# Two residual graph layers, one hyperbolic and one degree-normalised, over one adjacency

A Trainium2 kernel in raw Bass, and a series of changes to it. Each change is traced through the code, then its result is given.

Each engine runs its own program, and all ordering is by explicit semaphores. A head over `NB` = 4 blocks forms the layer-norm, the product with `W0` and the hyperbolic operand `v_cat`, with the scalar engine summing squares in `sq2` and exchanging norms with the vector engine through `cols`. The adjacency is then streamed twice in chunks through four `raw` slots; the scalar engine copies each chunk into `hi`, the vector engine writes the remainder into `lo`, and the tensor engine accumulates both in `num`. The chunk loop runs in pairs of row groups, and `epilogue_step` spreads the previous pair's normalisation, residual and second-layer operand over the chunks `k`. On the scalar engine `act_chain` counts the finished norm loops of the head, the norm loop of `k == 3` and the `Relu` loop of `k == 7`, and its thresholds in `epilogue_step` start from `chain0`.

## The reference

~~~python
import numpy as np
import jax
import jax.numpy as jnp
def _softmax(x, axis=-1):
    return jax.nn.softmax(x, axis=axis)
def _gelu(x):
    return jax.nn.gelu(x, approximate=True)
def _silu(x):
    return jax.nn.silu(x)
def _sigmoid(x):
    return jax.nn.sigmoid(x)
def _layernorm(x, axis=-1, eps=1e-05):
    m = jnp.mean(x, axis=axis, keepdims=True)
    v = jnp.var(x, axis=axis, keepdims=True)
    return (x - m) / jnp.sqrt(v + eps)
def _scatter_add(tgt, idx, src, axis=0):
    return tgt.at[idx].add(src)
def _segment_sum(src, seg, n):
    return jax.ops.segment_sum(src, seg, n)
kernel_name = 'mk_adj_preln_d2_adj_r2_13609b'
def setup_inputs(seed: int=0):
    np.random.seed(seed)
    _w = jnp.asarray
    def _rec_inputs():
        import jax
        import jax.numpy as jnp
        _gk = jax.random.key(seed)
        x = -6.503e-05 + 0.07158 * jax.random.normal(jax.random.fold_in(_gk, 1), (8192, 128), jnp.float32)
        _w = (1.0 + jnp.arange(8192, dtype=jnp.float32)) ** (-0.5)
        _w = _w / _w.mean()
        _pij = jnp.clip(0.000244141 * _w[:, None] * _w[None, :], 0.0, 1.0)
        _a = jax.random.uniform(jax.random.fold_in(_gk, 2), (8192, 8192)) < _pij
        _a = jnp.logical_or(_a, jnp.eye(8192, dtype=bool))
        _af = _a.astype(jnp.float32)
        _af = _af / jnp.maximum(_af.sum(-1, keepdims=True), 1.0)
        adj = _af
        return (x, adj)
    x, adj = _rec_inputs()
    def _L0_gnn_setup():
        import jax, jax.numpy as jnp
        import numpy as np
        EPS = 1e-05
        MIN_NORM = 1e-15
        def _norm(x):
            return jnp.maximum(jnp.linalg.norm(x, axis=-1, keepdims=True), MIN_NORM)
        def _artanh(x):
            return jnp.arctanh(jnp.clip(x, -1.0 + EPS, 1.0 - EPS))
        def expmap0(u):
            un = _norm(u)
            return jnp.tanh(un) * u / un
        def logmap0(y):
            yn = _norm(y)
            return _artanh(yn) * y / yn
        def mobius_matvec(W, x):
            mx = x @ W
            xn = _norm(x)
            mxn = _norm(mx)
            res = jnp.tanh(mxn / xn * _artanh(xn)) * mx / mxn
            zero = jnp.all(mx == 0.0, axis=-1, keepdims=True)
            return jnp.where(zero, 0.0, res)
        def mobius_scalar_mul(r, x):
            xn = _norm(x)
            return jnp.tanh(r * _artanh(xn)) * x / xn
        def _clamp_abs(x, eps=1e-10):
            return jnp.where(x >= 0.0, jnp.maximum(x, eps), jnp.minimum(x, -eps))
        key = jax.random.key(seed)
        k1, k2, k3 = jax.random.split(key, 3)
        N, D_IN, D_OUT = (4096, 128, 128)
        AVG_DEG = 64.0
        v = 0.1 * jax.random.normal(k1, (N, D_IN), dtype=jnp.float32)
        X = expmap0(v)
        mask = (jax.random.uniform(k2, (N, N)) < AVG_DEG / N).astype(jnp.float32)
        mask = mask + jnp.eye(N, dtype=jnp.float32)
        A_hat = mask / mask.sum(-1, keepdims=True)
        W = jax.random.uniform(k3, (D_IN, D_OUT), dtype=jnp.float32)
        return {'X': X, 'A_hat': A_hat, 'W': W}
    _L0_gnn_all = _L0_gnn_setup()
    _L0_gnn_in = {k: v for k, v in _L0_gnn_all.items() if k in ('W',)}
    del _L0_gnn_all
    def _L1_gnn_setup():
        import jax, jax.numpy as jnp
        import numpy as np
        N = 4096
        D_IN = 128
        D_OUT = 128
        key = jax.random.key(seed)
        k1, k2, k3, k4 = jax.random.split(key, 4)
        x = jax.random.normal(k1, (N, D_IN), dtype=jnp.float32)
        adj = jax.random.uniform(k2, (N, N), dtype=jnp.float32)
        bound = 1.0 / np.sqrt(D_IN)
        W = jax.random.uniform(k3, (D_OUT, D_IN), minval=-bound, maxval=bound, dtype=jnp.float32)
        b = jax.random.uniform(k4, (D_OUT,), minval=-bound, maxval=bound, dtype=jnp.float32)
        return {'x': x, 'adj': adj, 'W': W, 'b': b}
    _L1_gnn_all = _L1_gnn_setup()
    _L1_gnn_in = {k: v for k, v in _L1_gnn_all.items() if k in ('W', 'b')}
    del _L1_gnn_all
    return {'x': x, 'adj': adj, 'L0_gnn_W': _L0_gnn_in['W'], 'L1_gnn_W': _L1_gnn_in['W'], 'L1_gnn_b': _L1_gnn_in['b']}
def reference(x, adj, L0_gnn_W, L1_gnn_W, L1_gnn_b):
    import jax
    import jax.numpy as jnp
    def _L0_gnn_ref(X, A_hat, W):
        import jax, jax.numpy as jnp
        import numpy as np
        EPS = 1e-05
        MIN_NORM = 1e-15
        def _norm(x):
            return jnp.maximum(jnp.linalg.norm(x, axis=-1, keepdims=True), MIN_NORM)
        def _artanh(x):
            return jnp.arctanh(jnp.clip(x, -1.0 + EPS, 1.0 - EPS))
        def expmap0(u):
            un = _norm(u)
            return jnp.tanh(un) * u / un
        def logmap0(y):
            yn = _norm(y)
            return _artanh(yn) * y / yn
        def mobius_matvec(W, x):
            mx = x @ W
            xn = _norm(x)
            mxn = _norm(mx)
            res = jnp.tanh(mxn / xn * _artanh(xn)) * mx / mxn
            zero = jnp.all(mx == 0.0, axis=-1, keepdims=True)
            return jnp.where(zero, 0.0, res)
        def mobius_scalar_mul(r, x):
            xn = _norm(x)
            return jnp.tanh(r * _artanh(xn)) * x / xn
        def _clamp_abs(x, eps=1e-10):
            return jnp.where(x >= 0.0, jnp.maximum(x, eps), jnp.minimum(x, -eps))
        XW = mobius_matvec(W, X)
        sq = jnp.sum(XW * XW, axis=-1, keepdims=True)
        gamma = 2.0 / jnp.maximum(1.0 - sq, EPS)
        nominator = A_hat @ (gamma * XW)
        denominator = _clamp_abs(A_hat @ (gamma - 1.0))
        two_mean = nominator / denominator
        m = mobius_scalar_mul(0.5, two_mean)
        r = A_hat.sum(-1, keepdims=True)
        AXW = mobius_scalar_mul(r, m)
        return expmap0(jax.nn.relu(logmap0(AXW)))
    def _L1_gnn_ref(x, adj, W, b):
        import jax, jax.numpy as jnp
        import numpy as np
        N = 4096
        D_IN = 128
        D_OUT = 128
        rowsum = adj.sum(axis=1)
        d_inv_sqrt = jnp.power(rowsum, -0.5)
        d_inv_sqrt = jnp.where(jnp.isinf(d_inv_sqrt), 0.0, d_inv_sqrt)
        adj_norm = d_inv_sqrt[:, None] * adj * d_inv_sqrt[None, :]
        h = adj_norm @ x
        return h @ W.T + b
    h = jnp.maximum(_layernorm(x, axis=-1), 0.0)
    x = x + _L0_gnn_ref(h, adj, L0_gnn_W)
    h = jnp.maximum(_layernorm(x, axis=-1), 0.0)
    x = x + _L1_gnn_ref(h, adj, L1_gnn_W, L1_gnn_b)
    return x
_drawn_inputs = setup_inputs
def setup_inputs(seed=0):
    import zlib
    import numpy as np
    out = dict(_drawn_inputs(seed))
    spreads = {}
    factors = {}
    for name, (base, spread) in spreads.items():
        noise = np.random.default_rng([zlib.crc32(name.encode()), seed]).standard_normal(out[name].shape)
        drawn = base * np.exp(spread * noise) if base else spread * noise
        out[name] = jnp.asarray(drawn.astype(out[name].dtype))
    for name, factor in factors.items():
        out[name] = (out[name] * factor).astype(out[name].dtype)
    return out
~~~

## The kernel

This version passes the check below.

~~~python
from contextlib import ExitStack
import numpy as np
import concourse.bass as bass
from concourse import mybir
F32 = mybir.dt.float32
F32R = mybir.dt.float32r
U32 = mybir.dt.uint32
ALU = mybir.AluOpType
ACT = mybir.ActivationFunctionType
P = 128
D = 128
NT = 64
N = P * NT
Q = 4
G = NT // Q
CJ = NT // Q
CHUNK = Q * Q * P
CHUNKS = G * CJ
PAIRS = G // 2
PC = 2 * CJ
PT = 2 * Q
RAW = 4
VW = D + 2
PB = 16
NB = NT // PB
LN_EPS = 1e-5
MIN_NORM = 1e-15
ONE = float(np.float32(1.0 - 1e-5))
CLIP = float(np.arctanh(np.float64(np.float32(ONE))))
def build_program(nc, x, adj, W0, W1T, b1, ident_in, out):
    with ExitStack() as ctx:
        def sb(name, shape, dt=F32):
            return ctx.enter_context(nc.sbuf_tensor(name, shape, dt))
        def sem(name):
            return ctx.enter_context(nc.semaphore(name))
        x_sb = sb("x_sb", [P, NT, D])
        z_sb = sb("z_sb", [P, NT, D])
        v_cat = sb("v_cat", [P, NT, 2 * VW], F32R)
        v_l1 = v_cat[:].rearrange("p t c -> p (t c)")[:, 0:NT * 2 * D].rearrange("p (t c) -> p t c", t=NT)
        raw = sb("raw", [P, RAW, CHUNK])
        hi = sb("hi", [P, 2, CHUNK], F32R)
        lo = sb("lo", [P, 2, CHUNK], F32R)
        featT = sb("featT", [P, 2, Q * P])
        num_lo = sb("num_lo", [P, Q, VW])
        dr = sb("dr", [P, NT, 2])
        w0_sb = sb("w0_sb", [P, D])
        w1t_sb = sb("w1t_sb", [P, D])
        b_sb = sb("b_sb", [P, D])
        ident = sb("ident", [P, P])
        squares = sb("squares", [P, PT, D], mybir.dt.bfloat16)
        held = sb("held", [P, 1])
        dinv = sb("dinv", [P, NT])
        bn6 = sb("bn6", [P, PB, 6])
        mv = sb("mv", [P, 2, PB, 2])
        rstd = sb("rstd", [P, 2, PB])
        sq2 = sb("sq2", [P, 2, 2, PB])
        cols = sb("cols", [P, 24, 2 * PB])
        num = ctx.enter_context(nc.psum_tensor("num", [P, 8, 512], F32))
        x_landed = [sem(f"x_landed{b}") for b in range(NB)]
        consts_landed = sem("consts_landed")
        slot_landed = [sem(f"slot_landed{s}") for s in range(RAW)]
        hi_ready = sem("hi_ready")
        lo_ready = sem("lo_ready")
        chunk_used = sem("chunk_used")
        banks_free = sem("banks_free")
        dve_chain = sem("dve_chain")
        act_chain = sem("act_chain")
        ones_set = sem("ones_set")
        var_ready = sem("var_ready")
        std_ready = sem("std_ready")
        h_ready = sem("h_ready")
        hT_ps = sem("hT_ps")
        hT_ready = sem("hT_ready")
        mx_ready = sem("mx_ready")
        sums_ready = sem("sums_ready")
        norms_ready = sem("norms_ready")
        ln_in = sem("ln_in")
        ln_out = sem("ln_out")
        th_in = sem("th_in")
        th_out = sem("th_out")
        v_ready = sem("v_ready")
        vhi_ready = sem("vhi_ready")
        vlo_ready = sem("vlo_ready")
        numlo_ready = sem("numlo_ready")
        n_norm = sem("n_norm")
        e_ln_in = sem("e_ln_in")
        e_ln_out = sem("e_ln_out")
        u_scale = sem("u_scale")
        u_norm = sem("u_norm")
        e_th_in = sem("e_th_in")
        e_th_out = sem("e_th_out")
        x1_var = sem("x1_var")
        x1_std = sem("x1_std")
        v1_scale = sem("v1_scale")
        v1_ready = sem("v1_ready")
        x1b_ready = sem("x1b_ready")
        v2hi_ready = sem("v2hi_ready")
        v2lo_ready = sem("v2lo_ready")
        agg_ready = sem("agg_ready")
        lin_ready = sem("lin_ready")
        out_ready = sem("out_ready")
        stored = sem("stored")
        x_dram = x.rearrange("(p t) d -> p t d", t=NT)
        out_dram = out.rearrange("(p t) d -> p t d", t=NT)
        block = ctx.enter_context(nc.Block())
        @block.sync
        def _(sp):
            sp.dma_start(x_sb[:, 0:PB, :], x_dram[:, 0:PB, :]).then_inc(x_landed[0], 16)
            for dst, src in ((ident, ident_in), (w0_sb, W0), (w1t_sb, W1T)):
                sp.dma_start(dst[:], src).then_inc(consts_landed, 16)
            sp.dma_start(b_sb[:], b1.rearrange("(o d) -> o d", o=1).to_broadcast([P, D])).then_inc(consts_landed, 16)
            for b in range(1, NB):
                sp.dma_start(x_sb[:, b * PB:(b + 1) * PB, :], x_dram[:, b * PB:(b + 1) * PB, :]).then_inc(x_landed[b], 16)
            def load(c, slot):
                sp.dma_start(raw[:, slot, :], adj[bass.ds(c * P, P), :]).then_inc(slot_landed[slot], 16)
            def store(g):
                sp.wait_ge(out_ready, g + 1)
                sp.dma_start(out_dram[:, bass.ds(g * Q, Q), :], x_sb[:, bass.ds(g * Q, Q), :]).then_inc(stored, 16)
            for s in range(RAW):
                load(s, s)
            with sp.Fori(1, CHUNKS // RAW) as u:
                for s in range(RAW):
                    sp.wait_ge(lo_ready, u * RAW + (s - RAW + 1))
                    load(u * RAW + s, s)
            def pair(p):
                first = isinstance(p, int)
                for k in range(PC):
                    sp.wait_ge(lo_ready, p * PC + (CHUNKS + k - RAW + 1))
                    load(p * PC + k, k % RAW)
                    if k == 10 and not first:
                        store(p * 2 + (-1))
                    if k == 26:
                        store(p * 2)
            pair(0)
            with sp.Fori(1, PAIRS) as p:
                pair(p)
            store(G - 1)
            sp.wait_ge(stored, 16 * G)
        @block.gpsimd
        def _(pool):
            nc.gpsimd.memset(v_cat[:, :, D + 1:D + 2].bitcast(F32), 1.0).then_inc(ones_set, 1)
            nc.gpsimd.memset(v_cat[:, :, VW + D + 1:VW + D + 2].bitcast(F32), 0.0).then_inc(ones_set, 1)
            pool.wait_ge(consts_landed, 64)
            def residual(p):
                pool.wait_ge(v1_ready, p + 1)
                xs = x_sb[:, bass.ds(p * PT, PT), :]
                bias = b_sb[:].rearrange("p (o d) -> p o d", o=1).to_broadcast([P, PT, D])
                nc.gpsimd.tensor_tensor(xs, xs, bias, ALU.add).then_inc(x1b_ready, 1)
            with pool.Fori(0, PAIRS) as p:
                residual(p)
        @block.scalar
        def _(act):
            def std(b):
                act.wait_ge(var_ready, b + 1)
                nc.scalar.activation(rstd[:, b % 2, :], rstd[:, b % 2, :], ACT.Sqrt).then_inc(std_ready, 1)
            def h_norms(b):
                act.wait_ge(h_ready, b + 1)
                for i in range(PB):
                    ins = nc.scalar.activation(lo[:, 0, i * D:(i + 1) * D], z_sb[:, b * PB + i, :], ACT.Square,
                                               accum_out=sq2[:, b % 2, 0, i:i + 1])
                ins.then_inc(act_chain, 1)
            def move_hT(b):
                for q in range(b * Q, b * Q + Q):
                    act.wait_ge(hT_ps, q + 1)
                    if q >= 2:
                        act.wait_ge(mx_ready, q - 1)
                    nc.scalar.activation(featT[:, q % 2, :], num[:, 6 + q % 2, :], ACT.Copy).then_inc(hT_ready, 1)
            def mx_norms(b):
                act.wait_ge(mx_ready, b * Q + Q)
                act.wait_ge(act_chain, 2 * b + 1)
                for i in range(PB):
                    q = b * Q + i // Q
                    ins = nc.scalar.activation(lo[:, 1, i * D:(i + 1) * D], num[:, q % 6, (i % Q) * D:(i % Q + 1) * D], ACT.Square,
                                               accum_out=sq2[:, b % 2, 1, i:i + 1])
                ins.then_inc(act_chain, 1)
                act.wait_ge(act_chain, 2 * b + 2)
                nc.scalar.activation(cols[:, 0, :], sq2[:, b % 2, :, :].rearrange("p a b -> p (a b)"), ACT.Sqrt).then_inc(norms_ready, 1)
            for b in range(NB):
                std(b)
                h_norms(b)
                move_hT(b)
                mx_norms(b)
                act.wait_ge(ln_in, b + 1)
                nc.scalar.activation(cols[:, 5, 0:PB], cols[:, 4, 0:PB], ACT.Ln).then_inc(ln_out, 1)
                act.wait_ge(th_in, b + 1)
                nc.scalar.activation(cols[:, 12, 0:PB], cols[:, 11, 0:PB], ACT.Tanh).then_inc(th_out, 1)
                act.wait_ge(v_ready, b + 1)
                act.wait_ge(ones_set, 2)
                nc.scalar.activation(v_cat[:, b * PB:(b + 1) * PB, 0:D], z_sb[:, b * PB:(b + 1) * PB, :], ACT.Copy)
                nc.scalar.activation(v_cat[:, b * PB:(b + 1) * PB, D], cols[:, 15, 0:PB], ACT.Copy).then_inc(vhi_ready, 1)
            chain0 = 2 * NB
            def split_hi(p, k, done):
                c0 = done + k
                act.wait_ge(slot_landed[k % RAW], p * (PC // RAW * 16) + (16 * (c0 // RAW) + 16))
                if not (isinstance(p, int) and c0 < 2):
                    act.wait_ge(chunk_used, p * PC + (c0 - 1))
                nc.scalar.activation(hi[:, k % 2, :], raw[:, k % RAW, :], ACT.Copy).then_inc(hi_ready, 1)
            def take_num_lo(g, par):
                act.wait_ge(chunk_used, g * CJ + CJ)
                act.wait_ge(banks_free, g + 2)
                nc.scalar.activation(num_lo[:], num[:, 4 * par:4 * par + 4, VW:2 * VW], ACT.Copy).then_inc(numlo_ready, 1)
            def tile_norms(t0, base):
                for i in range(PT):
                    ins = nc.scalar.activation(squares[:, i, :], z_sb[:, bass.ds(t0 + i, 1), :].rearrange("p a b -> p (a b)"), ACT.Square,
                                               accum_out=sq2[:, 0, base, i:i + 1])
                return ins
            def wait_holder():
                nc.scalar.activation(held[:], cols[:, 13, 0:1], ACT.Copy)
            def epilogue_step(k, p):
                t0 = p * PT + (-PT)
                if k == 2:
                    take_num_lo(p * 2 + (-1), 1)
                if k == 3:
                    act.wait_ge(banks_free, p * 2 + 2)
                    tile_norms(t0, 0).then_inc(act_chain, 1)
                    act.wait_ge(act_chain, p * 2 + (chain0 - 1))
                    nc.scalar.activation(cols[:, 0, 0:PT], sq2[:, 0, 0, 0:PT], ACT.Sqrt).then_inc(n_norm, 1)
                if k == 5:
                    act.wait_ge(e_ln_in, p)
                    nc.scalar.activation(cols[:, 5, 0:PT], cols[:, 4, 0:PT], ACT.Ln).then_inc(e_ln_out, 1)
                if k == 7:
                    act.wait_ge(u_scale, p)
                    wait_holder()
                    for i in range(PT):
                        zt = z_sb[:, bass.ds(t0 + i, 1), :].rearrange("p a b -> p (a b)")
                        ins = nc.scalar.activation(zt, zt, ACT.Relu, scale=cols[:, 13, i:i + 1])
                    ins.then_inc(act_chain, 1)
                if k == 8:
                    act.wait_ge(act_chain, p * 2 + chain0)
                    wait_holder()
                    tile_norms(t0, 1).then_inc(u_norm, 1)
                    act.wait_ge(u_norm, p * 2 + (-1))
                    nc.scalar.activation(cols[:, 0, 0:PT], sq2[:, 0, 1, 0:PT], ACT.Sqrt).then_inc(u_norm, 1)
                if k == 9:
                    act.wait_ge(e_th_in, p)
                    nc.scalar.activation(cols[:, 12, 0:PT], cols[:, 11, 0:PT], ACT.Tanh).then_inc(e_th_out, 1)
                if k == 11:
                    act.wait_ge(x1_var, p)
                    nc.scalar.activation(cols[:, 16, 0:2 * PT], cols[:, 16, 0:2 * PT], ACT.Sqrt).then_inc(x1_std, 1)
                if k == 12:
                    act.wait_ge(v1_scale, p)
                    wait_holder()
                    for i in range(PT):
                        zt = z_sb[:, bass.ds(t0 + i, 1), :].rearrange("p a b -> p (a b)")
                        xt = x_sb[:, bass.ds(t0 + i, 1), :].rearrange("p a b -> p (a b)")
                        ins = nc.scalar.activation(zt, xt, ACT.Relu, scale=cols[:, 18, i:i + 1], bias=cols[:, 19, i:i + 1])
                    ins.then_inc(v1_ready, 1)
            def pair0(p):
                first = isinstance(p, int)
                for k in range(PC):
                    split_hi(p, k, 0)
                    if not first:
                        epilogue_step(k, p)
                    if k == CJ + 2:
                        take_num_lo(p * 2, 0)
            pair0(0)
            with act.Fori(1, PAIRS) as p:
                pair0(p)
            def split_v_hi(b):
                act.wait_ge(chunk_used, CHUNKS)
                act.wait_ge(v1_ready, 2 * b + 2)
                nc.scalar.activation(v_l1[:, b * PB:(b + 1) * PB, 0:D], z_sb[:, b * PB:(b + 1) * PB, :], ACT.Copy).then_inc(v2hi_ready, 1)
            def take_agg(g, par):
                act.wait_ge(chunk_used, g * CJ + (CHUNKS + CJ))
                if not (isinstance(g, int) and g < 1):
                    act.wait_ge(lin_ready, g)
                nc.scalar.activation(featT[:, par, :], num[:, par, :], ACT.Copy).then_inc(agg_ready, 1)
            def pair1(p):
                first = isinstance(p, int)
                for k in range(PC):
                    split_hi(p, k, CHUNKS)
                    if first:
                        epilogue_step(k, PAIRS)
                        if k < CJ and k % Q == 1:
                            split_v_hi(k // Q)
                    elif k == 2:
                        take_agg(p * 2 + (-1), 1)
                    if k == CJ + 2:
                        take_agg(p * 2, 0)
            pair1(0)
            with act.Fori(1, PAIRS) as p:
                pair1(p)
            take_agg(G - 1, 1)
        @block.vector
        def _(dve):
            count = [0]
            def link(ins, base=0):
                count[0] += 1
                ins.then_inc(dve_chain, 1)
                dve.wait_ge(dve_chain, base + count[0])
            V = nc.vector
            def artanh_before_ln(z, n, base):
                link(V.tensor_scalar(cols[:, 2, 0:n], z, -1.0, 1.0, ALU.mult, ALU.add), base)
                link(V.reciprocal(cols[:, 3, 0:n], cols[:, 2, 0:n]), base)
                return V.scalar_tensor_tensor(out=cols[:, 4, 0:n], in0=z, scalar=1.0, in1=cols[:, 3, 0:n],
                                              op0=ALU.add, op1=ALU.mult)
            def artanh_series(z, n, base):
                w, s = cols[:, 6, 0:n], cols[:, 7, 0:n]
                V.tensor_scalar(cols[:, 8, 0:n], z, 0.1, None, ALU.is_lt)
                link(V.tensor_tensor(w, z, z, ALU.mult), base)
                link(V.tensor_scalar(s, w, 1.0 / 9, None, ALU.mult), base)
                for c in (1.0 / 7, 1.0 / 5, 1.0 / 3):
                    link(V.scalar_tensor_tensor(out=s, in0=s, scalar=c, in1=w, op0=ALU.add, op1=ALU.mult), base)
                link(V.scalar_tensor_tensor(out=s, in0=s, scalar=1.0, in1=z, op0=ALU.add, op1=ALU.mult), base)
            def artanh_after_ln(n, base, between=lambda: None):
                a = cols[:, 9, 0:n]
                link(V.tensor_scalar(a, cols[:, 5, 0:n], 0.5, None, ALU.mult), base)
                between()
                link(V.copy_predicated(a, cols[:, 8, 0:n].bitcast(U32), cols[:, 7, 0:n]), base)
                return a
            def stats(b):
                dve.wait_ge(x_landed[b], 16)
                for i in range(PB):
                    ins = V.bn_stats(bn6[:, i, :], x_sb[:, b * PB + i, :])
                link(ins)
                for i in range(PB):
                    ins = V.bn_aggr(mv[:, b % 2, i, :], bn6[:, i, :])
                link(ins)
                V.tensor_scalar(rstd[:, b % 2, :], mv[:, b % 2, :, 1], LN_EPS, None, ALU.add).then_inc(var_ready, 1)
            def h_of(b):
                dve.wait_ge(std_ready, b + 1)
                link(V.reciprocal(rstd[:, b % 2, :], rstd[:, b % 2, :]))
                for i in range(PB):
                    ins = V.tensor_scalar(z_sb[:, b * PB + i, :], x_sb[:, b * PB + i, :], mv[:, b % 2, i, 0:1],
                                          rstd[:, b % 2, i:i + 1], ALU.subtract, ALU.mult)
                link(ins)
                zb = z_sb[:, b * PB:(b + 1) * PB, :]
                V.tensor_scalar(zb, zb, 0.0, None, ALU.max).then_inc(h_ready, 1)
            def operand(b):
                n = PB
                dve.wait_ge(norms_ready, b + 1)
                norms = cols[:, 1, :]
                link(V.tensor_scalar(norms, cols[:, 0, :], MIN_NORM, None, ALU.max))
                z = cols[:, 10, 0:n]
                link(V.tensor_scalar(z, norms[:, 0:n], ONE, None, ALU.min))
                artanh_before_ln(z, n, 0).then_inc(ln_in, 1)
                artanh_series(z, n, 0)
                rn = cols[:, 14, :]
                link(V.reciprocal(rn, norms))
                w = cols[:, 11, 0:n]
                link(V.tensor_tensor(w, norms[:, n:2 * n], rn[:, 0:n], ALU.mult))
                dve.wait_ge(ln_out, b + 1)
                a = artanh_after_ln(n, 0)
                V.tensor_tensor(w, w, a, ALU.mult).then_inc(th_in, 1)
                dve.wait_ge(th_out, b + 1)
                c, s, gm = cols[:, 13, 0:n], cols[:, 16, 0:n], cols[:, 17, 0:n]
                link(V.tensor_tensor(c, cols[:, 12, 0:n], rn[:, n:2 * n], ALU.mult))
                link(V.tensor_tensor(s, c, cols[:, 0, n:2 * n], ALU.mult))
                link(V.tensor_tensor(s, s, s, ALU.mult))
                link(V.tensor_scalar(s, s, -1.0, 1.0, ALU.mult, ALU.add))
                link(V.tensor_scalar(s, s, LN_EPS, None, ALU.max))
                link(V.reciprocal(gm, s))
                link(V.scalar_tensor_tensor(out=c, in0=gm, scalar=2.0, in1=c, op0=ALU.mult, op1=ALU.mult))
                V.tensor_scalar(cols[:, 15, 0:n], gm, 2.0, -1.0, ALU.mult, ALU.add)
                for i in range(Q):
                    q = b * Q + i
                    zq = z_sb[:, q * Q:(q + 1) * Q, :]
                    mx = num[:, q % 6, :].rearrange("p (a b) -> p a b", a=Q)
                    cb = cols[:, 13, i * Q:(i + 1) * Q].rearrange("p (a o) -> p a o", o=1).to_broadcast([P, Q, D])
                    ins = V.tensor_tensor(zq, mx, cb, ALU.mult)
                ins.then_inc(v_ready, 1)
                dve.wait_ge(vhi_ready, b + 1)
                vb = v_cat[:, b * PB:(b + 1) * PB, :]
                V.tensor_tensor(vb[:, :, VW:VW + D], z_sb[:, b * PB:(b + 1) * PB, :], vb[:, :, 0:D].bitcast(F32), ALU.subtract)
                V.tensor_tensor(vb[:, :, VW + D], cols[:, 15, 0:n], vb[:, :, D].bitcast(F32), ALU.subtract).then_inc(vlo_ready, 1)
            stats(0)
            h_of(0)
            for b in range(NB):
                if b + 1 < NB:
                    stats(b + 1)
                operand(b)
                if b + 1 < NB:
                    h_of(b + 1)
            dve.wait_ge(vlo_ready, NB)
            V.memset(cols[:, 20, 0:1], 0.0).then_inc(banks_free, 2)
            chain0 = count[0]
            def split_lo(p, k, done):
                dve.wait_ge(hi_ready, p * PC + (done + k + 1))
                V.tensor_tensor(lo[:, k % 2, :], raw[:, k % RAW, :], hi[:, k % 2, :].bitcast(F32), ALU.subtract).then_inc(lo_ready, 1)
            def take_num(g, par):
                dve.wait_ge(numlo_ready, g + 1)
                bank = num[:, 4 * par:4 * par + 4, :]
                V.tensor_tensor(z_sb[:, bass.ds(g * Q, Q), :], bank[:, :, 0:D], num_lo[:, :, 0:D], ALU.add)
                V.tensor_tensor(dr[:, bass.ds(g * Q, Q), :], bank[:, :, D:VW], num_lo[:, :, D:VW], ALU.add).then_inc(banks_free, 1)
            LINKS = 31
            def epilogue_step(k, p):
                n = PT
                base = p * LINKS + (chain0 - LINKS)
                t0 = p * PT + (-PT)
                den = dr[:, bass.ds(t0, n), 0:1].rearrange("p a b -> p (a b)")
                r = dr[:, bass.ds(t0, n), 1:2].rearrange("p a b -> p (a b)")
                z, tn, inv, w = cols[:, 10, 0:n], cols[:, 1, 0:n], cols[:, 14, 0:n], cols[:, 11, 0:n]
                if k == 2:
                    count[0] = 0
                    take_num(p * 2 + (-1), 1)
                if k == 3:
                    dve.wait_ge(banks_free, p * 2 + 2)
                    ge, lt = cols[:, 15, 0:n], cols[:, 16, 0:n]
                    V.tensor_scalar(ge, den, 0.0, None, ALU.is_ge)
                    link(V.tensor_scalar(lt, den, 0.0, None, ALU.is_lt), base)
                    V.scalar_tensor_tensor(out=ge, in0=den, scalar=1e-10, in1=ge, op0=ALU.max, op1=ALU.mult)
                    link(V.scalar_tensor_tensor(out=lt, in0=den, scalar=-1e-10, in1=lt, op0=ALU.min, op1=ALU.mult), base)
                    link(V.tensor_tensor(inv, ge, lt, ALU.add), base)
                    link(V.reciprocal(inv, inv), base)
                if k == 4:
                    dve.wait_ge(n_norm, p)
                    link(V.scalar_tensor_tensor(out=tn, in0=inv, scalar=-1.0, in1=inv, op0=ALU.mult, op1=ALU.max), base)
                    link(V.tensor_tensor(tn, tn, cols[:, 0, 0:n], ALU.mult), base)
                    link(V.tensor_scalar(tn, tn, MIN_NORM, None, ALU.max), base)
                    link(V.tensor_scalar(z, tn, ONE, None, ALU.min), base)
                    artanh_before_ln(z, n, base).then_inc(e_ln_in, 1)
                if k == 5:
                    artanh_series(z, n, base)
                    link(V.reciprocal(tn, tn), base)
                    link(V.tensor_tensor(inv, inv, tn, ALU.mult), base)
                if k == 6:
                    dve.wait_ge(e_ln_out, p)
                    a = artanh_after_ln(n, base, lambda: V.tensor_scalar(w, r, 0.5, None, ALU.mult))
                    link(V.tensor_tensor(w, w, a, ALU.mult), base)
                    link(V.tensor_scalar(w, w, CLIP, -CLIP, ALU.min, ALU.max), base)
                    V.tensor_tensor(cols[:, 13, 0:n], w, inv, ALU.mult).then_inc(u_scale, 1)
                if k == 8:
                    dve.wait_ge(u_norm, p * 2)
                    V.tensor_scalar(w, cols[:, 0, 0:n], MIN_NORM, None, ALU.max).then_inc(e_th_in, 1)
                if k == 9:
                    dve.wait_ge(e_th_in, p)
                    link(V.reciprocal(cols[:, 15, 0:n], w), base)
                    dve.wait_ge(e_th_out, p)
                    link(V.tensor_tensor(cols[:, 15, 0:n], cols[:, 15, 0:n], cols[:, 12, 0:n], ALU.mult), base)
                    for i in range(n):
                        xt = x_sb[:, bass.ds(t0 + i, 1), :].rearrange("p a b -> p (a b)")
                        zt = z_sb[:, bass.ds(t0 + i, 1), :].rearrange("p a b -> p (a b)")
                        ins = V.scalar_tensor_tensor(out=xt, in0=zt, scalar=cols[:, 15, i:i + 1], in1=xt, op0=ALU.mult, op1=ALU.add)
                    link(ins, base)
                if k == 10:
                    for i in range(n):
                        ins = V.bn_stats(bn6[:, i, :], x_sb[:, bass.ds(t0 + i, 1), :].rearrange("p a b -> p (a b)"))
                    link(ins, base)
                    zero = cols[:, 15, 0:n]
                    V.tensor_scalar(zero, r, 0.0, None, ALU.is_equal)
                    for i in range(n):
                        ins = V.bn_aggr(mv[:, 0, i, :], bn6[:, i, :])
                    link(ins, base)
                    V.tensor_scalar(cols[:, 16, 0:n], mv[:, 0, 0:n, 1], LN_EPS, None, ALU.add)
                    link(V.tensor_tensor(cols[:, 16, n:2 * n], r, zero, ALU.add), base)
                    V.tensor_scalar(cols[:, 17, 0:n], zero, -1.0, 1.0, ALU.mult, ALU.add).then_inc(x1_var, 1)
                if k == 11:
                    dve.wait_ge(x1_std, p)
                    link(V.reciprocal(cols[:, 16, 0:2 * n], cols[:, 16, 0:2 * n]), base)
                    dt = dinv[:, bass.ds(t0, n)]
                    link(V.tensor_tensor(dt, cols[:, 16, n:2 * n], cols[:, 17, 0:n], ALU.mult), base)
                    link(V.tensor_tensor(cols[:, 18, 0:n], cols[:, 16, 0:n], dt, ALU.mult), base)
                    V.scalar_tensor_tensor(out=cols[:, 19, 0:n], in0=mv[:, 0, 0:n, 0], scalar=-1.0, in1=cols[:, 18, 0:n],
                                           op0=ALU.mult, op1=ALU.mult).then_inc(v1_scale, 1)
                    assert count[0] == LINKS
            def pair0(p):
                first = isinstance(p, int)
                for k in range(PC):
                    split_lo(p, k, 0)
                    if not first:
                        epilogue_step(k, p)
                    if k == CJ + 2:
                        take_num(p * 2, 0)
            pair0(0)
            with dve.Fori(1, PAIRS) as p:
                pair0(p)
            def split_v_lo(b):
                dve.wait_ge(v2hi_ready, b + 1)
                vb = v_l1[:, b * PB:(b + 1) * PB, :]
                V.tensor_tensor(vb[:, :, D:2 * D], z_sb[:, b * PB:(b + 1) * PB, :], vb[:, :, 0:D].bitcast(F32), ALU.subtract).then_inc(v2lo_ready, 1)
            def output(g, par):
                dve.wait_ge(lin_ready, g + 1)
                for q in range(Q):
                    xt = x_sb[:, bass.ds(g * Q + q, 1), :].rearrange("p a b -> p (a b)")
                    ins = V.scalar_tensor_tensor(out=xt, in0=num[:, 2 + par, q * D:(q + 1) * D], scalar=dinv[:, bass.ds(g * Q + q, 1)],
                                                 in1=xt, op0=ALU.mult, op1=ALU.add)
                ins.then_inc(out_ready, 1)
            def pair1(p):
                first = isinstance(p, int)
                for k in range(PC):
                    split_lo(p, k, CHUNKS)
                    if first:
                        epilogue_step(k, PAIRS)
                        if k < CJ and k % Q == 1:
                            split_v_lo(k // Q)
                        if k == CJ:
                            dve.wait_ge(x1b_ready, PAIRS)
                    elif k == 4:
                        output(p * 2 + (-1), 1)
                    if k == CJ + 4:
                        output(p * 2, 0)
            pair1(0)
            with dve.Fori(1, PAIRS) as p:
                pair1(p)
            output(G - 1, 1)
        @block.tensor
        def _(pe):
            pe.wait_ge(consts_landed, 64)
            for q in range(G):
                b = q // Q
                pe.wait_ge(h_ready, b + 1)
                if q >= 2:
                    pe.wait_ge(hT_ready, q - 1)
                for i in range(Q):
                    ins = nc.tensor.transpose(num[:, 6 + q % 2, i * P:(i + 1) * P], z_sb[:, q * Q + i, :], ident[:])
                ins.then_inc(hT_ps, 1)
                pe.wait_ge(hT_ready, q + 1)
                if q >= 6:
                    pe.wait_ge(v_ready, (q - 6) // Q + 1)
                for i in range(Q):
                    ins = nc.tensor.matmul(num[:, q % 6, i * D:(i + 1) * D], featT[:, q % 2, i * P:(i + 1) * P], w0_sb[:], start=True, stop=True)
                ins.then_inc(mx_ready, 1)
            pe.wait_ge(vlo_ready, NB)
            def chunk0(par, s, quad, value, first, last):
                pe.wait_ge(lo_ready, value)
                for jq in range(Q):
                    v = v_cat[:, bass.ds(quad * Q + jq, 1), :].rearrange("p a b -> p (a b)")
                    for q in range(Q):
                        at = slice((jq * Q + q) * P, (jq * Q + q + 1) * P)
                        nc.tensor.matmul(num[:, 4 * par + q, 0:2 * VW], hi[:, s, at], v, start=first and jq == 0, stop=False, skip_group_check=True)
                        ins = nc.tensor.matmul(num[:, 4 * par + q, 0:VW], lo[:, s, at], v[:, 0:VW], start=False, stop=last and jq == Q - 1, skip_group_check=True)
                ins.then_inc(chunk_used, 1)
            with pe.Fori(0, PAIRS) as p:
                for par in range(2):
                    pe.wait_ge(banks_free, p * 2 + (par + 1))
                    for s in range(2):
                        chunk0(par, s, s, p * PC + (par * CJ + s + 1), s == 0, False)
                    with pe.Fori(1, CJ // 2) as u:
                        for s in range(2):
                            chunk0(par, s, u * 2 + s, p * PC + u * 2 + (par * CJ + s + 1), False, False)
            def linear(g, par):
                pe.wait_ge(agg_ready, g + 1)
                if not (isinstance(g, int) and g < 1):
                    pe.wait_ge(out_ready, g)
                for q in range(Q):
                    ins = nc.tensor.matmul(num[:, 2 + par, q * D:(q + 1) * D], featT[:, par, q * P:(q + 1) * P], w1t_sb[:], start=True, stop=True)
                ins.then_inc(lin_ready, 1)
            def pair1(p):
                first = isinstance(p, int)
                for par in range(2):
                    if first:
                        pe.wait_ge(banks_free, G + 1)
                    else:
                        pe.wait_ge(agg_ready, p * 2 + (par - 1))
                    for k in range(CJ):
                        pe.wait_ge(lo_ready, p * PC + (CHUNKS + par * CJ + k + 1))
                        if first and par == 0 and k % Q == 0:
                            pe.wait_ge(v2lo_ready, k // Q + 1)
                        acc = num[:, par, :]
                        for jq in range(Q):
                            v = v_l1[:, k * Q + jq, :]
                            at = slice(jq * Q * P, (jq + 1) * Q * P)
                            nc.tensor.matmul(acc, v[:, 0:D], hi[:, k % 2, at], start=k == 0 and jq == 0, stop=False, skip_group_check=True)
                            nc.tensor.matmul(acc, v[:, 0:D], lo[:, k % 2, at], start=False, stop=False, skip_group_check=True)
                            ins = nc.tensor.matmul(acc, v[:, D:2 * D], hi[:, k % 2, at], start=False, stop=k == CJ - 1 and jq == Q - 1, skip_group_check=True)
                        ins.then_inc(chunk_used, 1)
                        if k == 3 and not (first and par == 0):
                            linear(p * 2 + (par - 1), 1 - par)
            pair1(0)
            with pe.Fori(1, PAIRS) as p:
                pair1(p)
            linear(G - 1, 1)
def kernel(x, adj, L0_gnn_W, L1_gnn_W, L1_gnn_b):
    import concourse.bacc as _bacc
    from concourse.bass_utils import run_bass_kernel_spmd as _run
    a = np.asarray(adj).reshape(P, G, Q, P, CJ, Q).transpose(1, 4, 3, 5, 2, 0)
    arrays = {
        "x": np.ascontiguousarray(x),
        "adj": np.ascontiguousarray(a).reshape(CHUNKS * P, CHUNK),
        "W0": np.ascontiguousarray(L0_gnn_W),
        "W1T": np.ascontiguousarray(np.asarray(L1_gnn_W).T),
        "b1": np.ascontiguousarray(L1_gnn_b),
        "identity": np.eye(P, dtype=np.float32),
    }
    nc = _bacc.Bacc("TRN2", target_bir_lowering=False, num_devices=1)
    args = [nc.dram_tensor(n, v.shape, mybir.dt.from_np(v.dtype), kind="ExternalInput").ap() for n, v in arrays.items()]
    args.append(nc.dram_tensor("out", (N, D), F32, kind="ExternalOutput").ap())
    build_program(nc, *args)
    r = _run(nc, [arrays], core_ids=[0])
    return r.results[0]["out"]
~~~

## The check

Each version is built for the chip and then run in the instruction-level simulator with its race detector on. The run must end, and the outputs must be finite and agree with the reference within bounds. A version can fail by a data race (a PSUM bank conflict among them), a semaphore race, a deadlock, NaN or inf, wrong values, a read of memory that it has not written, or a refusal by the build. The simulator fills memory that was never written with NaN and refuses most reads of bytes that still belong to an earlier tile.

## Change 1, to the kernel above

~~~diff
--- before.py
+++ after.py
@@ -47,7 +47,7 @@
         w1t_sb = sb("w1t_sb", [P, D])
         b_sb = sb("b_sb", [P, D])
         ident = sb("ident", [P, P])
-        squares = sb("squares", [P, PT, D], mybir.dt.bfloat16)
+        squares = sb("squares", [P, PB, D], mybir.dt.bfloat16)
         held = sb("held", [P, 1])
         dinv = sb("dinv", [P, NT])
         bn6 = sb("bn6", [P, PB, 6])
@@ -156,7 +156,7 @@
             def h_norms(b):
                 act.wait_ge(h_ready, b + 1)
                 for i in range(PB):
-                    ins = nc.scalar.activation(lo[:, 0, i * D:(i + 1) * D], z_sb[:, b * PB + i, :], ACT.Square,
+                    ins = nc.scalar.activation(squares[:, i, :], z_sb[:, b * PB + i, :], ACT.Square,
                                                accum_out=sq2[:, b % 2, 0, i:i + 1])
                 ins.then_inc(act_chain, 1)
             def move_hT(b):
@@ -170,7 +170,7 @@
                 act.wait_ge(act_chain, 2 * b + 1)
                 for i in range(PB):
                     q = b * Q + i // Q
-                    ins = nc.scalar.activation(lo[:, 1, i * D:(i + 1) * D], num[:, q % 6, (i % Q) * D:(i % Q + 1) * D], ACT.Square,
+                    ins = nc.scalar.activation(squares[:, i, :], num[:, q % 6, (i % Q) * D:(i % Q + 1) * D], ACT.Square,
                                                accum_out=sq2[:, b % 2, 1, i:i + 1])
                 ins.then_inc(act_chain, 1)
                 act.wait_ge(act_chain, 2 * b + 2)
~~~

The change doubles the length of `squares` from `PT` to `PB` tiles and makes `h_norms` and `mx_norms` write their discarded squares there instead of into the halves of `lo`. Two things are to be checked: whether all SBUF tensors, with the larger `squares`, still fit in a partition, and whether the `act_chain` waits order every reuse of `squares` across `h_norms`, `mx_norms` and `tile_norms`.

The tensors are allocated in the printed order, and `cols` comes last. Per partition, `x_sb`, `z_sb` and `raw` take 32,768 bytes each, `v_cat` 66,560, `hi` and `lo` 16,384 each, `featT` 4,096, `num_lo` 2,080, and `dr` through `ident` five times 512, which makes 206,368. `squares` is now 16 * 128 * 2 = 4,096 bytes, and `held` through `sq2` add 1,284, so 211,748 bytes stand in front of `cols`. The Trainium skill (SBUF — State Buffer) gives 224 KiB less 16 KiB of DMA scratch, 212,992 bytes. That leaves at most 1,244 bytes, and `cols` needs 24 * 32 * 4 = 3,072.

In `mx_norms` the wait for `2 * b + 1` follows the squares of `h_norms`, and the wait for `2 * b + 2` follows its own. `tile_norms(t0, 0)` is followed by its `act_chain` wait and `tile_norms(t0, 1)` by one on `u_norm`, and within a loop each `i` has its own slice. The reuse is ordered, but the build stops earlier, when it cannot place `cols`.

Verdict: the build refuses it.

Result: the version was refused by the build.

~~~text
AssertionError: ran out of SBUF while allocating tensor cols (dt.float32[128, 24, 32]); need 3072B, have 1056B (base=228288, top=229344)
  line 578, in kernel: build_program(nc, *args)
  line 57, in build_program: cols = sb("cols", [P, 24, 2 * PB])
  line 33, in sb: return ctx.enter_context(nc.sbuf_tensor(name, shape, dt))
~~~

## Change 2, to the kernel above

~~~diff
--- before.py
+++ after.py
@@ -227,7 +227,6 @@
                     ins.then_inc(act_chain, 1)
                 if k == 8:
                     act.wait_ge(act_chain, p * 2 + chain0)
-                    wait_holder()
                     tile_norms(t0, 1).then_inc(u_norm, 1)
                     act.wait_ge(u_norm, p * 2 + (-1))
                     nc.scalar.activation(cols[:, 0, 0:PT], sq2[:, 0, 1, 0:PT], ACT.Sqrt).then_inc(u_norm, 1)
@@ -239,7 +238,6 @@
                     nc.scalar.activation(cols[:, 16, 0:2 * PT], cols[:, 16, 0:2 * PT], ACT.Sqrt).then_inc(x1_std, 1)
                 if k == 12:
                     act.wait_ge(v1_scale, p)
-                    wait_holder()
                     for i in range(PT):
                         zt = z_sb[:, bass.ds(t0 + i, 1), :].rearrange("p a b -> p (a b)")
                         xt = x_sb[:, bass.ds(t0 + i, 1), :].rearrange("p a b -> p (a b)")
~~~

The change removes the `wait_holder()` call before `tile_norms` at `k == 8` and the one before the scaled `Relu` loop at `k == 12` in the scalar engine's `epilogue_step`. Two things are to be checked: whether the `act_chain` wait alone orders `tile_norms` after the `Relu` writes to `z_sb`, and whether the `v1_scale` wait alone orders the `k == 12` reads of `cols` 18 and 19.

`h_norms` and `mx_norms` each add one to `act_chain` per block, so it stands at 2 * 4 = 8 = `chain0` when the pairs begin. Each epilogue adds two more, on the last `Square` of `k == 3` and on the last `Relu` of `k == 7`. The count after the `Relu` loop is therefore 8 + 2p, exactly what `act.wait_ge(act_chain, p * 2 + chain0)` demands: 10 at p = 1. The Trainium skill (PSUM — Partial Sum Buffer) states that an increment attached to an engine instruction fires on its completion and that ScalarE's queue is strict FIFO. The wait holds `tile_norms` by itself; the removed copy into `held` incremented nothing.

The vector engine writes `cols` 18 under `link`, which waits for that write, and then writes `cols` 19 with `.then_inc(v1_scale, 1)`, once per epilogue. `act.wait_ge(v1_scale, p)` thus passes only after both. The `x_sb` update and the reads of `z_sb` at `k == 9` are also linked ahead of it, so the `Relu` loop finds its inputs complete.

Verdict: it passes the check.

Result: the version passed the check.

## Change 3, on top of change 2

~~~diff
--- before.py
+++ after.py
@@ -47,8 +47,7 @@
         w1t_sb = sb("w1t_sb", [P, D])
         b_sb = sb("b_sb", [P, D])
         ident = sb("ident", [P, P])
-        squares = sb("squares", [P, PT, D], mybir.dt.bfloat16)
-        held = sb("held", [P, 1])
+        junk = sb("junk", [P, P])
         dinv = sb("dinv", [P, NT])
         bn6 = sb("bn6", [P, PB, 6])
         mv = sb("mv", [P, 2, PB, 2])
@@ -167,13 +166,12 @@
                     nc.scalar.activation(featT[:, q % 2, :], num[:, 6 + q % 2, :], ACT.Copy).then_inc(hT_ready, 1)
             def mx_norms(b):
                 act.wait_ge(mx_ready, b * Q + Q)
-                act.wait_ge(act_chain, 2 * b + 1)
                 for i in range(PB):
                     q = b * Q + i // Q
-                    ins = nc.scalar.activation(lo[:, 1, i * D:(i + 1) * D], num[:, q % 6, (i % Q) * D:(i % Q + 1) * D], ACT.Square,
+                    ins = nc.scalar.activation(junk[:], num[:, q % 6, (i % Q) * D:(i % Q + 1) * D], ACT.Square,
                                                accum_out=sq2[:, b % 2, 1, i:i + 1])
                 ins.then_inc(act_chain, 1)
-                act.wait_ge(act_chain, 2 * b + 2)
+                act.wait_ge(act_chain, b + 1)
                 nc.scalar.activation(cols[:, 0, :], sq2[:, b % 2, :, :].rearrange("p a b -> p (a b)"), ACT.Sqrt).then_inc(norms_ready, 1)
             for b in range(NB):
                 std(b)
@@ -188,7 +186,7 @@
                 act.wait_ge(ones_set, 2)
                 nc.scalar.activation(v_cat[:, b * PB:(b + 1) * PB, 0:D], z_sb[:, b * PB:(b + 1) * PB, :], ACT.Copy)
                 nc.scalar.activation(v_cat[:, b * PB:(b + 1) * PB, D], cols[:, 15, 0:PB], ACT.Copy).then_inc(vhi_ready, 1)
-            chain0 = 2 * NB
+            chain0 = NB
             def split_hi(p, k, done):
                 c0 = done + k
                 act.wait_ge(slot_landed[k % RAW], p * (PC // RAW * 16) + (16 * (c0 // RAW) + 16))
@@ -201,11 +199,11 @@
                 nc.scalar.activation(num_lo[:], num[:, 4 * par:4 * par + 4, VW:2 * VW], ACT.Copy).then_inc(numlo_ready, 1)
             def tile_norms(t0, base):
                 for i in range(PT):
-                    ins = nc.scalar.activation(squares[:, i, :], z_sb[:, bass.ds(t0 + i, 1), :].rearrange("p a b -> p (a b)"), ACT.Square,
+                    ins = nc.scalar.activation(junk[:], z_sb[:, bass.ds(t0 + i, 1), :].rearrange("p a b -> p (a b)"), ACT.Square,
                                                accum_out=sq2[:, 0, base, i:i + 1])
                 return ins
             def wait_holder():
-                nc.scalar.activation(held[:], cols[:, 13, 0:1], ACT.Copy)
+                nc.scalar.activation(junk[:, 0:1], cols[:, 13, 0:1], ACT.Copy)
             def epilogue_step(k, p):
                 t0 = p * PT + (-PT)
                 if k == 2:
@@ -238,6 +236,7 @@
                     nc.scalar.activation(cols[:, 16, 0:2 * PT], cols[:, 16, 0:2 * PT], ACT.Sqrt).then_inc(x1_std, 1)
                 if k == 12:
                     act.wait_ge(v1_scale, p)
+                    wait_holder()
                     for i in range(PT):
                         zt = z_sb[:, bass.ds(t0 + i, 1), :].rearrange("p a b -> p (a b)")
                         xt = x_sb[:, bass.ds(t0 + i, 1), :].rearrange("p a b -> p (a b)")
~~~

The change replaces `squares` and `held` with one `junk` tile, also used by `mx_norms`, drops one `act_chain` wait, renumbers the others with `chain0 = NB`, and restores `wait_holder()` at `k == 12`. Two things are to be checked: whether successive writes to `junk` need no further ordering, and whether each `act_chain` threshold equals the increments made once the results it guards in `sq2` and `z_sb` are complete.

`mx_norms` issues `PB` = 16 `Square` activations per block, and every one now writes the whole of `junk[:]`. Between two of them there is no wait, and only the last carries `ins.then_inc(act_chain, 1)`. In the version it starts from, each `i` wrote its own slice of `lo[:, 1, ...]`. The Trainium skill (ScalarE: Activation LUTs) says back-to-back ACTIVATEs overlap, so being queued in order does not show that the square for `i` = 0 has finished writing when `i` = 1 writes the same bytes. In `mx_norms(0)` the second square is therefore an unordered write to `junk`, a data race under the check. No line reads `junk`, so this overlap alone would not harm a chip.

`h_norms` still increments `act_chain`, so the count is 1 before the squares of `mx_norms(0)`. The new `act.wait_ge(act_chain, b + 1)` asks for 1 and does not hold the `Sqrt` for them, and `chain0 = NB` is 4 where 8 increments are made. That second fault is real, but it lies behind the loop that races first.

Verdict: it fails with a data race.

Result: the version failed with a data race.

~~~text
RaceCondition: Single-core race (core 0)
WRITE(junk) without proper synchronization with prior op WRITE(junk) which is Activation instruction #22, but this WRITE is only synchronized with Activation instructions through #21.
Prior Instruction I-659 : ACT Activation wait:S[mx_ready]>=4 out=[dt.float32@junk_set:[[128, 128], [1, 128]], dt.float32@sq2_set+16:[[64, 128], [1, 1]]] in=[dt.float32@num_set:[[4096, 128], [1, 128]], 0, 1, 0] func=ActivationFunctionType.Square 
Current Instruction I-660 : ACT Activation out=[dt.float32@junk_set:[[128, 128], [1, 128]], dt.float32@sq2_set+17:[[64, 128], [1, 1]]] in=[dt.float32@num_set+128:[[4096, 128], [1, 128]], 0, 1, 0] func=ActivationFunctionType.Square 
~~~

## Change 4, on top of change 2

~~~diff
--- before.py
+++ after.py
@@ -47,8 +47,7 @@
         w1t_sb = sb("w1t_sb", [P, D])
         b_sb = sb("b_sb", [P, D])
         ident = sb("ident", [P, P])
-        squares = sb("squares", [P, PT, D], mybir.dt.bfloat16)
-        held = sb("held", [P, 1])
+        junk = sb("junk", [P, P])
         dinv = sb("dinv", [P, NT])
         bn6 = sb("bn6", [P, PB, 6])
         mv = sb("mv", [P, 2, PB, 2])
@@ -156,9 +155,9 @@
             def h_norms(b):
                 act.wait_ge(h_ready, b + 1)
                 for i in range(PB):
-                    ins = nc.scalar.activation(lo[:, 0, i * D:(i + 1) * D], z_sb[:, b * PB + i, :], ACT.Square,
+                    ins = nc.scalar.activation(junk[:], z_sb[:, b * PB + i, :], ACT.Square,
                                                accum_out=sq2[:, b % 2, 0, i:i + 1])
-                ins.then_inc(act_chain, 1)
+                return ins
             def move_hT(b):
                 for q in range(b * Q, b * Q + Q):
                     act.wait_ge(hT_ps, q + 1)
@@ -188,7 +187,7 @@
                 act.wait_ge(ones_set, 2)
                 nc.scalar.activation(v_cat[:, b * PB:(b + 1) * PB, 0:D], z_sb[:, b * PB:(b + 1) * PB, :], ACT.Copy)
                 nc.scalar.activation(v_cat[:, b * PB:(b + 1) * PB, D], cols[:, 15, 0:PB], ACT.Copy).then_inc(vhi_ready, 1)
-            chain0 = 2 * NB
+            chain0 = NB
             def split_hi(p, k, done):
                 c0 = done + k
                 act.wait_ge(slot_landed[k % RAW], p * (PC // RAW * 16) + (16 * (c0 // RAW) + 16))
@@ -201,11 +200,11 @@
                 nc.scalar.activation(num_lo[:], num[:, 4 * par:4 * par + 4, VW:2 * VW], ACT.Copy).then_inc(numlo_ready, 1)
             def tile_norms(t0, base):
                 for i in range(PT):
-                    ins = nc.scalar.activation(squares[:, i, :], z_sb[:, bass.ds(t0 + i, 1), :].rearrange("p a b -> p (a b)"), ACT.Square,
+                    ins = nc.scalar.activation(junk[:], z_sb[:, bass.ds(t0 + i, 1), :].rearrange("p a b -> p (a b)"), ACT.Square,
                                                accum_out=sq2[:, 0, base, i:i + 1])
                 return ins
             def wait_holder():
-                nc.scalar.activation(held[:], cols[:, 13, 0:1], ACT.Copy)
+                nc.scalar.activation(junk[:, 0:1], cols[:, 13, 0:1], ACT.Copy)
             def epilogue_step(k, p):
                 t0 = p * PT + (-PT)
                 if k == 2:
@@ -238,6 +237,7 @@
                     nc.scalar.activation(cols[:, 16, 0:2 * PT], cols[:, 16, 0:2 * PT], ACT.Sqrt).then_inc(x1_std, 1)
                 if k == 12:
                     act.wait_ge(v1_scale, p)
+                    wait_holder()
                     for i in range(PT):
                         zt = z_sb[:, bass.ds(t0 + i, 1), :].rearrange("p a b -> p (a b)")
                         xt = x_sb[:, bass.ds(t0 + i, 1), :].rearrange("p a b -> p (a b)")
~~~

The change replaces `squares` and `held` with one `junk` tile that `h_norms` also writes, removes the `act_chain` increment from `h_norms`, sets `chain0 = NB`, and restores `wait_holder()` at `k == 12`. Two things are to be checked: whether the `act_chain` waits in `mx_norms` can be met by the increments issued before them, and whether successive writes to `junk` need no further ordering.

With `return ins` in `h_norms`, and its result unused by the caller, the head increments `act_chain` only on the last square of `mx_norms`. That function still has `act.wait_ge(act_chain, 2 * b + 1)` before its squares. At b = 0 the wait needs 1, the count is 0, and the only increments come later in the same engine's program. The scalar engine would wait there for itself, a deadlock. In the block loop, though, `h_norms(0)` and `move_hT(0)` come before that wait.

`h_norms(0)` waits once, for `h_ready`, and then issues 16 squares that all write the whole of `junk[:]`. No wait or increment stands between them, where the version it starts from gave each `i` its own slice of `lo[:, 0, ...]`. Back-to-back activations overlap on this engine, so the square for `i` = 1 writes bytes whose earlier write, for `i` = 0, has not been shown complete. The race detector meets this unordered write before the stuck wait. No line reads `junk`, so the overlap alone would leave a chip's results intact; the wait would hang it.

Verdict: it fails with a data race.

Result: the version failed with a data race.

~~~text
RaceCondition: Single-core race (core 0)
WRITE(junk) without proper synchronization with prior op WRITE(junk) which is Activation instruction #2, but this WRITE is only synchronized with Activation instructions through #1.
Prior Instruction I-632 : ACT Activation wait:S[h_ready]>=1 out=[dt.float32@junk_set:[[128, 128], [1, 128]], dt.float32@sq2_set:[[64, 128], [1, 1]]] in=[dt.float32@z_sb_set:[[8192, 128], [1, 128]], 0, 1, 0] func=ActivationFunctionType.Square 
Current Instruction I-633 : ACT Activation out=[dt.float32@junk_set:[[128, 128], [1, 128]], dt.float32@sq2_set+1:[[64, 128], [1, 1]]] in=[dt.float32@z_sb_set+128:[[8192, 128], [1, 128]], 0, 1, 0] func=ActivationFunctionType.Square 
~~~

## Change 5, to the kernel above

~~~diff
--- before.py
+++ after.py
@@ -188,7 +188,7 @@
                 act.wait_ge(ones_set, 2)
                 nc.scalar.activation(v_cat[:, b * PB:(b + 1) * PB, 0:D], z_sb[:, b * PB:(b + 1) * PB, :], ACT.Copy)
                 nc.scalar.activation(v_cat[:, b * PB:(b + 1) * PB, D], cols[:, 15, 0:PB], ACT.Copy).then_inc(vhi_ready, 1)
-            chain0 = 2 * NB
+            chain0 = NB
             def split_hi(p, k, done):
                 c0 = done + k
                 act.wait_ge(slot_landed[k % RAW], p * (PC // RAW * 16) + (16 * (c0 // RAW) + 16))
~~~

The change sets the scalar engine's `chain0`, the base of the `act_chain` thresholds in its `epilogue_step`, to `NB` instead of `2 * NB`. Two things are to be checked: whether the `k == 3` wait holds the `Sqrt` until `tile_norms` has finished writing `sq2`, and whether the `k == 8` wait holds `tile_norms` until the `Relu` instructions have finished writing `z_sb`.

In the head `h_norms` and `mx_norms` each increment `act_chain` once for each of four blocks, and `mx_norms(3)` waits for `2 * b + 2` = 8, so the count is 8 before any pair starts. With `chain0` = 4, the `k == 3` wait `act.wait_ge(act_chain, p * 2 + (chain0 - 1))` asks for 5 at p = 1. The increment on the last of the eight `Square` activations of `tile_norms(t0, 0)` would be the ninth, so the wait is already satisfied when it is reached. The `Sqrt` after it reads `sq2[:, 0, 0, 0:PT]`, the sums those activations write through `accum_out`. Nothing else stands between them, and activations overlap on this engine, so the read of `sq2` is unordered: a data race at the first epilogue.

The `k == 8` wait asks for p * 2 + 4 = 6, also below 8, so it does not hold `tile_norms(t0, 1)` for the `Relu` writes to `z_sb`; `wait_holder()` reads only `cols` 13. That is the same fault, five chunks later, so the `Sqrt` is met first.

Verdict: it fails with a data race.

Result: the version failed with a data race.

~~~text
RaceCondition: Single-core race (core 0)
READ(sq2) without proper synchronization with prior op WRITE(sq2) which is Activation instruction #207, but this READ is only synchronized with Activation instructions through #205.
Prior Instruction I-1015 : ACT Activation out=[dt.bfloat16@squares_set:[[1024, 128], [1, 128]], dt.float32@sq2_set:[[64, 128], [1, 1]]] in=[dt.float32@z_sb_set:R[Activation_tmp_1013][[8192, 128], [1, 128]], 0, 1, 0] func=ActivationFunctionType.Square 
Current Instruction I-1082 : ACT Activation wait:S[act_chain]>=R[Activation_tmp_1079] out=[dt.float32@cols_set:[[768, 128], [1, 8]]] in=[dt.float32@sq2_set:[[64, 128], [1, 8]], 0, 1, 0] func=ActivationFunctionType.Sqrt  update:S[n_norm]++1
~~~
